# A change to a kernel

A Trainium2 kernel in Tile. Each change is traced through the code before it is run; then its result is given, and at the end why.

## The inputs

The reference program's inputs, by name, type and shape:

~~~text
L0_attn_a_batch: float32 [2, 2048, 256]
L0_attn_a_W_qkv: float32 [256, 768]
L0_attn_a_u_qkv: float32 [768]
L0_attn_a_sigma_qkv: float32 [1]
L0_attn_a_W_proj: float32 [256, 256]
L0_attn_a_u_proj: float32 [256]
L0_attn_a_sigma_proj: float32 [1]
L0_attn_b_W1: float32 [256, 256]
L0_attn_b_b1: float32 [256]
L0_attn_b_W2: float32 [16, 256]
L0_attn_b_b2: float32 [16]
L0_attn_b_W3: float32 [16, 256]
L0_attn_b_b3: float32 [16]
L0_attn_b_A: float32 [256, 16]
L0_ffn_gate_w: float32 [8, 256]
L0_ffn_gate_b: float32 [8]
L0_ffn_w1: float32 [8, 256, 256]
L0_ffn_b1: float32 [8, 256]
L0_ffn_w3: float32 [8, 256, 256]
L0_ffn_b3: float32 [8, 256]
L0_ffn_w2: float32 [8, 256, 256]
L0_ffn_b2: float32 [8, 256]
L0_ffn_ws1: float32 [512, 256]
L0_ffn_bs1: float32 [512]
L0_ffn_ws3: float32 [512, 256]
L0_ffn_bs3: float32 [512]
L0_ffn_ws2: float32 [256, 512]
L0_ffn_bs2: float32 [256]
~~~

## The kernel

This version passes the check below. Parts that the changes do not touch are left out, as marked.

~~~python
from contextlib import ExitStack
import concourse.bass as bass
import concourse.tile as tile
from concourse import mybir
from concourse._compat import with_exitstack
from concourse.masks import make_identity
F32 = mybir.dt.float32
BF16 = mybir.dt.bfloat16
I32 = mybir.dt.int32
AF = mybir.ActivationFunctionType
ALU = mybir.AluOpType
AX = mybir.AxisListType
PSUM = bass.MemoryType.PSUM
P = 128
D = 256
B = 2
N = 2048
H = 16
HD = 16
NG = 4
CH = 512
NB = CH // P
NCH = N // CH
TC = B * NCH
E = 8
TOPK = 2
SH = 512
NS = 16
NZ = D + 2 * NS
EPS = 1e-5
MASKED = -1e30
BLK = N // P
EB = (TOPK * N + E * (P - 1)) // P
WE = 3 * 2 * D
BE = 3 * D
XTS = 3
XNS = 4
FW = 8
WORDS = -(-EB // FW)
QTS = 6
KTS = NG * (NCH + 1)
LOW = -3e38
LAG = 3
@with_exitstack
def hybrid_block(
# ... lines 46 to 67 left out
):
    nc = tc.nc
    const = ctx.enter_context(tc.tile_pool(name="const", bufs=1))
    small = ctx.enter_context(tc.tile_pool(name="small", bufs=3))
    X = []
    for c in range(TC):
        t = const.tile([P, NB, D], F32, tag=f"x{c}", name=f"x{c}")
        X.append(t)
    def load_x(c):
        return X[c], x[c * CH:(c + 1) * CH, :].rearrange("(n p) d -> p n d", p=P)
    for c in range(2):
        nc.sync.dma_start(*load_x(c))
    ident = const.tile([P, P], F32, tag="ident", name="ident")
    make_identity(nc, ident)
    nhalf = const.tile([P, NB], F32, tag="nhalf", name="nhalf")
    nc.gpsimd.memset(nhalf, -0.5)
    def stat_steps(xc, nm, halves=False):
        st = small.tile([P, NB, 6], F32, tag="lnst", name=f"lnst_{nm}")
        mv = small.tile([P, NB, 2], F32, tag="lnmv", name=f"lnmv_{nm}")
        ve = small.tile([P, NB], F32, tag="lnve", name=f"lnve_{nm}")
        rs = small.tile([P, NB], F32, tag="lnrs", name=f"lnrs_{nm}")
        for i in range(NB):
            nc.vector.bn_stats(st[:, i, :], xc[:, i, :])
            nc.vector.bn_aggr(mv[:, i, :], st[:, i, :])
            if i == 1 and halves:
                yield 1
        nc.vector.tensor_scalar_add(ve, mv[:, :, 1], EPS)
        nc.gpsimd.tensor_tensor(rs, ve, nhalf, ALU.pow)
        yield 1
        return mv, rs
    def norm_steps(xc, xn, nm, stats=None, eng=None):
        mv, rs = stats or (yield from stat_steps(xc, nm))
        for i in range(NB):
            (eng or nc.vector).tensor_scalar(
                xn[:, i, :], xc[:, i, :], mv[:, i, 0:1], rs[:, i:i + 1], ALU.subtract, ALU.mult
            )
        yield 1
    def flip_steps(xn, xT, bank, nm):
        for d in range(2):
            ps = bank(f"flip_{nm}_{d}")
            for i in range(NB):
                nc.tensor.transpose(
                    ps[:, i * P:(i + 1) * P], xn[:, i, d * P:(d + 1) * P], ident
                )
            nc.scalar.copy(xT[:, d, :], ps)
            yield 1
    XS = [tc.dram_tile([EB * P, D], F32, name=f"xs{b}") for b in range(B)]
    YS = [tc.dram_tile([EB * P, D], F32, name=f"ys{b}") for b in range(B)]
    with tc.tile_pool(name="aw", bufs=1) as aw, ExitStack() as aw_ctx:
        maskq = aw.tile([P, CH], F32, tag="maskq", name="maskq")
        nc.gpsimd.memset(maskq, 0.0)
        nc.gpsimd.affine_select(
            out=maskq[:, CH - P:], in_=maskq[:, CH - P:], pattern=[[-1, P]],
            compare_op=ALU.is_ge, fill=MASKED, base=0, channel_multiplier=1,
        )
        junk = aw.tile([P, CH], BF16, tag="junk", name="junk")
        zeros = aw.tile([P, D], F32, tag="zeros", name="zeros")
        nc.gpsimd.memset(zeros, 0.0)
        later = [load_x(c) for c in range(2, TC)]
        later += [
            (t.rearrange("(p r) d -> p r d", p=P)[:, r, :], zeros) for t in XS for r in range(EB)
        ]
        heads = ident.rearrange("p (j r) -> p j r", r=32)
        kbias = aw.tile([P, 1], F32, tag="kbias", name="kbias")
        nc.vector.reduce_sum(kbias, heads[:, :, HD], axis=AX.X)
        qsel = aw.tile([P, 1], F32, tag="qsel", name="qsel")
        nc.vector.reduce_sum(qsel, heads[:, :, 0:HD], axis=AX.XY)
        nc.vector.tensor_scalar(qsel, qsel, HD ** -0.5, None, ALU.mult)
        nmax = []
        for i in range(2):
            t = aw.tile([P, NB, 32], F32, tag=f"nmax{i}", name=f"nmax{i}")
            nc.gpsimd.memset(t, 0.0)
            nmax.append(t)
        KT = []
        for i in range(KTS):
            t = aw.tile([P, CH], F32, tag=f"kT{i}", name=f"kT{i}")
            KT.append(t)
        V = []
        for c in range(NCH):
            t = aw.tile([P, NB, H, 32], F32, tag=f"v{c}", name=f"v{c}")
            V.append(t)
        ptp = aw_ctx.enter_context(tc.tile_pool(name="ptp", bufs=6))
        def wide(nm):
            return ptp.tile([P, 2, CH], F32, tag="pt", name=nm).rearrange("p a n -> p (a n)")
        def load_w(w_d, u_d, s_d, cols, nm):
            w = aw.tile([P, 2, cols], F32, tag=f"w_{nm}", name=f"w_{nm}")
            nc.scalar.dma_start(w, w_d.rearrange("(c p) n -> p c n", p=P))
            if cols > D:
                u = wide(f"u_{nm}")[:, 0:cols]
            else:
                u = aw.tile([P, cols], F32, tag="u", name=f"u_{nm}")
            nc.scalar.dma_start(u, u_d.partition_broadcast(P))
            sp = aw.tile([P, 1], F32, tag=f"sp_{nm}", name=f"sp_{nm}")
            nc.scalar.dma_start(sp, s_d.rearrange("a b -> (a b)").partition_broadcast(P))
            return w, u, sp
        loaded = load_w(wqkv, uqkv, sqkv, 3 * D, "qkv")
        w_qkv = loaded[0]
        ones = aw.tile([P, P], F32, tag="ones", name="ones")
        nc.gpsimd.memset(ones, 1.0)
        def spectral(w, u, sp, cols, nm, bank):
            n = cols // P
            v = aw.tile([P, 2], F32, tag=f"v_{nm}", name=f"v_{nm}")
            for c in range(2):
                nc.vector.tensor_tensor_reduce(
                    wide(f"t_{nm}_{c}")[:, 0:cols], w[:, c, :], u, 1.0, 0.0, ALU.mult, ALU.add, v[:, c:c + 1]
                )
            ps = bank(f"psr_{nm}")
            for m in range(n):
                for c in range(2):
                    nc.tensor.matmul(
                        ps[:, m:m + 1], w[:, c, m * P:(m + 1) * P], v[:, c:c + 1],
                        start=c == 0, stop=c == 1,
                    )
            r = aw.tile([P, n], F32, tag=f"r_{nm}", name=f"r_{nm}")
            nc.vector.tensor_copy(r, ps[:, 0:n])
            s = aw.tile([P, 2], F32, tag=f"s_{nm}", name=f"s_{nm}")
            nc.vector.tensor_mul(v, v, v)
            nc.vector.tensor_mul(r, r, r)
            nc.vector.reduce_sum(s[:, 0:1], v, axis=AX.X)
            nc.vector.reduce_sum(s[:, 1:2], r, axis=AX.X)
            ps = bank(f"pss_{nm}")
            nc.tensor.matmul(ps[:, 0:2], ones, s, start=True, stop=True)
            f = aw.tile([P, 1], F32, tag=f"f_{nm}", name=f"f_{nm}")
            ru = aw.tile([P, 1], F32, tag=f"ru_{nm}", name=f"ru_{nm}")
            nc.vector.reciprocal(f, ps[:, 0:1])
            nc.vector.tensor_mul(f, f, ps[:, 1:2])
            nc.gpsimd.tensor_tensor(ru, f, nhalf[:, 0:1], ALU.pow)
            nc.vector.tensor_mul(f, f, ru)
            nc.vector.reciprocal(f, f)
            nc.vector.tensor_mul(f, f, sp)
            return f
        with ExitStack() as ac:
            xnp = ac.enter_context(tc.tile_pool(name="xnp", bufs=1))
            xtp = ac.enter_context(tc.tile_pool(name="xtp", bufs=3))
            skp = ac.enter_context(tc.tile_pool(name="skp", bufs=2))
            qtp = ac.enter_context(tc.tile_pool(name="qtp", bufs=QTS))
            oap = ac.enter_context(tc.tile_pool(name="oap", bufs=2))
            otp = ac.enter_context(tc.tile_pool(name="otp", bufs=2))
            okp = ac.enter_context(tc.tile_pool(name="okp", bufs=1))
            ps_st = ac.enter_context(tc.tile_pool(name="ps_st", bufs=2, space=PSUM))
            ps_m = ac.enter_context(tc.tile_pool(name="ps_m", bufs=4, space=PSUM))
            xnT, kT, qT, otok = {}, {}, {}, {}
            factors, nk, stats = {}, [0], {}
            order = [[0, 1, 2, 3], [1, 2, 3, 0]]
            LAST = (1, 0)
            def bank(nm):
                return ps_m.tile([P, CH], F32, tag="mm", name=nm)
            def prepare(b, c, g):
                if g == 0:
                    xn = xnp.tile([P, NB, D], F32, tag="xn", name=f"xna_{b}_{c}")
                    yield from norm_steps(
                        X[b * NCH + c], xn, f"a{b}_{c}", stats.pop((b, c)), nc.gpsimd
                    )
                    t = xnT[b, c] = xtp.tile([P, 2, CH], F32, tag="xnT", name=f"xnTa_{b}_{c}")
                    yield from flip_steps(xn, t, bank, f"a{b}_{c}")
                ps = bank(f"psk_{b}_{g}_{c}")
                for d in range(2):
                    nc.tensor.matmul(
                        ps, w_qkv[:, d, g * P:(g + 1) * P], xnT[b, c][:, d, :],
                        start=d == 0, stop=d == 1,
                    )
                held = (b, c) == LAST
                qT[b, g, c] = qtp.tile(
                    [P, CH], F32, tag=f"qT{g}" if held else "qT", name=f"qT_{b}_{g}_{c}",
                    bufs=1 if held else QTS,
                )
                nc.scalar.activation(qT[b, g, c], ps, AF.Identity, scale=factors["q"])
                sk = skp.tile([P, CH], F32, tag="sk", name=f"sk_{b}_{g}_{c}")
                nc.scalar.activation(sk, ps, AF.Identity, scale=factors["k"])
                t = kT[b, g, c] = KT[nk[0] % KTS]
                if nk[0] < KTS:
                    nc.gpsimd.tensor_copy(t, kbias.to_broadcast([P, CH]))
                nk[0] += 1
                for j in range(4):
                    o = 32 * j + HD
                    nc.sync.dma_start(t[o - HD:o, :], sk[o:o + HD, :])
                yield
            def make_v(b, c, i):
                ps = bank(f"psv_{b}_{c}_{i}")
                for k in range(2):
                    for d in range(2):
# ... lines 249 to 253 left out
                nc.vector.tensor_scalar(
                    V[c][:, i:i + 2].rearrange("p n h r -> p (n h) r")[:, :, 0:HD],
                    ps.rearrange("p (n d) -> p n d", d=HD), factors["k"], None, ALU.mult,
                )
            class Maxima:
                def __init__(self, b, c, g):
                    self.unit, self.q = (b, c, g), qT[b, g, c]
                    self.part = small.tile(
                        [P, NB, 4, NCH], F32, tag="part", name=f"part_{b}_{g}_{c}"
                    )
                    self.full = [(kc, i) for kc in range(c) for i in range(NB)] + [(c, NB - 1)]
                    self.diag = [(c, i) for i in reversed(range(NB - 1))]
                    self.left = len(self.full) + len(self.diag)
                def pick(self, n):
                    self.left -= 1
                    for k, (_, i) in enumerate(self.diag):
                        if (i + 1) * P == n:
                            return self.diag.pop(k)
                    return self.full.pop(0) if self.full else self.diag.pop(0)
                def step(self, kc, i, j0):
                    b, c, g = self.unit
                    last = kc == c
                    n = (i + 1) * P if last else CH
                    pair = []
                    for j in range(j0, j0 + 2):
                        r = slice(32 * j, 32 * j + 32)
                        ps = bank(f"psm_{b}_{g}_{c}_{i}_{kc}_{j}")
                        nc.tensor.matmul(
                            ps[:, :n], self.q[r, i * P:(i + 1) * P], kT[b, g, kc][r, :n],
                            start=True, stop=True,
                        )
                        pair.append((j, ps))
                    for j, ps in pair:
                        m = self.part[:, i, j, kc:kc + 1]
                        if last:
# ... lines 289 to 291 left out
                            )
                        else:
                            nc.vector.reduce_max(m, ps[:, :n], axis=AX.X)
            def shift(b, c, g, part, t):
                nc.vector.tensor_reduce(
                    t[:, :, 0:4], part[:, :, :, 0:c + 1], AX.X, ALU.max, negate=True
                )
                tt = small.tile([P, NB * 32], F32, tag="nmt", name=f"nmt_{b}_{g}_{c}", bufs=2)
                nc.vector.transpose(tt, t.rearrange("p n r -> p (n r)"))
                rows = qT[b, g, c][HD::32, :].rearrange("j (n a t) -> j n a t", a=4, t=32)
                for a in range(4):
                    nc.sync.dma_start(
                        rows[:, :, a, :],
                        tt[32 * a:32 * a + 4, :].rearrange("j (n t) -> j n t", t=32),
                    )
            acc = {}
            def softmaxes(b, c, g):
                q = qT[b, g, c]
                for n, kb in enumerate([*range(NB * c, NB * (c + 1)), *range(NB * c)]):
                    diag = kb >= NB * c
                    off = (kb - NB * c) * P if diag else 0
                    ks = slice((kb % NB) * P, (kb % NB + 1) * P)
                    k = kT[b, g, kb // NB]
                    pts = []
                    for h in range(2):
                        st = ps_st.tile([P, 2, CH], F32, tag="st", name=f"st_{b}_{g}_{c}_{kb}_{h}")
                        for i in range(2):
                            r = slice(32 * (2 * h + i), 32 * (2 * h + i) + 32)
                            nc.tensor.matmul(
                                st[:, i, off:], k[r, ks], q[r, off:], start=True, stop=True
                            )
                        pt = ptp.tile([P, 2, CH], F32, tag="pt", name=f"pt_{b}_{g}_{c}_{kb}_{h}")
# ... lines 324 to 332 left out
            def values(b, c, g, n, kb, off, pts):
                o = bank(f"o_{b}_{g}_{c}_{kb}")
                for j in range(4):
                    nc.tensor.matmul(
                        o[32 * j:32 * j + 32, off:], V[kb // NB][:, kb % NB, 4 * g + j, :],
                        pts[j // 2][:, j % 2, off:], start=True, stop=True,
                    )
                if n == 0:
                    acc[b, c, g] = oap.tile([P, CH], F32, tag="oa", name=f"oa_{b}_{g}_{c}")
                    nc.scalar.copy(acc[b, c, g], o)
                else:
                    t = oap.tile([P, CH], F32, tag="op", name=f"op_{b}_{g}_{c}_{kb}", bufs=2)
# ... lines 345 to 347 left out
            def finish(b, c, g):
                ot = acc.pop((b, c, g))
                ps = bank(f"pso_{b}_{g}_{c}")
                for i in range(NB):
                    nc.tensor.transpose(ps[:, i * P:(i + 1) * P], ot[:, i * P:(i + 1) * P], ident)
                pv = ps.rearrange("p (m r) -> p m r", r=32)
                rc = small.tile([P, NB * 4], F32, tag="rc", name=f"rc_{b}_{g}_{c}")
                nc.vector.reciprocal(rc, pv[:, :, HD])
                if g == 0:
                    otok[b, c] = okp.tile([P, NB, NG, 4 * HD], F32, tag="otok", name=f"otok_{b}_{c}")
                nc.vector.tensor_tensor(
                    otok[b, c][:, :, g, :].rearrange("p n (j d) -> p n j d", d=HD),
                    pv[:, :, 0:HD].rearrange("p (n j) d -> p n j d", j=4),
                    rc.rearrange("p (n j) -> p n j", j=4).unsqueeze(3).to_broadcast([P, NB, 4, HD]),
                    ALU.mult,
                )
            def project(b, c, i, box):
                if i not in box:
                    tk = otok[b, c].rearrange("p n g e -> p n (g e)")
                    ps = bank(f"psf_{b}_{c}_{i}")
                    for k in range(2):
                        for d in range(2):
# ... lines 370 to 373 left out
                    box[i] = otp.tile([P, CH], F32, tag="oT", name=f"oT_{b}_{c}_{i}")
                    nc.scalar.copy(box[i], ps)
                    return
                pj = bank(f"psj_{b}_{c}_{i}")
                for k in range(2):
                    for d in range(2):
# ... lines 380 to 383 left out
                        )
                xs = X[b * NCH + c][:, i:i + 2, :].rearrange("p n d -> p (n d)")
                nc.vector.scalar_tensor_tensor(xs, pj, factors["p"], xs, ALU.mult, ALU.add)
            units = [(b, c, g) for b in range(B) for c in order[b] for g in range(NG)]
            def preparations(n):
                todo = [units[n + 1]] if n + 1 < len(units) else []
                todo = [u for u in todo if u[:2] != LAST]
                if units[n][:2] == (0, NCH - 1):
                    todo.append((*LAST, units[n][2]))
                return (
                    (s for u in todo for s in prepare(*u)),
                    sum(4 if u[2] == 0 else 1 for u in todo),
                )
            ahead = {}
            for n in range(len(units)):
                for u in ([units[n + 1]] if n + 1 < len(units) else []) + [
                    (*LAST, units[n][2])
                ] * (units[n][:2] == (0, NCH - 1)):
                    if u[2] == 0 and (u[:2] != LAST or n < NG * NCH):
                        ahead[n - 2] = u[:2]
            def statistics(b, c):
                stats[b, c] = yield from stat_steps(X[b * NCH + c], f"a{b}_{c}", True)
            def make_vs(b, c):
                todo = [(b, c, 0), (b, c, 2)] if (b, c) != LAST else []
                if b == LAST[0] and c == order[b][0]:
                    todo += [(*LAST, 0), (*LAST, 2)]
                for k, v in enumerate(todo):
                    after(k + 1, make_v, *v)
            tick = [0]
            due = []
            def after(k, fn, *args):
                due.append((tick[0] + k, fn, args))
            def proceed():
                tick[0] += 1
                now = [d for d in due if d[0] <= tick[0]]
                due[:] = [d for d in due if d[0] > tick[0]]
                for _, fn, args in now:
                    fn(*args)
            def count(c):
                return NB * (c + 1)
            ready, mx, sm, behind = {}, None, None, None
            nm, na = 0, 0
            ac.enter_context(tc.manual_schedule())
            for _ in statistics(*units[0][:2]):
                pass
            first = prepare(*units[0])
            for _ in range(3):
                next(first)
            f = factors["k"] = spectral(*loaded, 3 * D, "qkv", bank)
            factors["q"] = aw.tile([P, 1], F32, tag="fq", name="fq")
            nc.vector.tensor_mul(factors["q"], f, qsel)
            for _ in first:
                pass
            for t in V:
                nc.gpsimd.memset(t, 1.0)
            loaded = load_w(wproj, uproj, sproj, D, "proj")
            w_proj = loaded[0]
            coming, steps, stat = iter(()), 0, iter(())
            while na < len(units) or due or behind:
                cols, n_m = CH, CH
                run_a = na < len(units) and ready.get(na, tick[0] + 1) <= tick[0]
                run_m = nm < len(units) and nm - na < QTS - 1
                if run_a:
                    u = units[na]
                    if sm is None:
                        sm = softmaxes(*u)
                        left_a = count(u[1])
                        if u[2] == 0 and u[0] == 1:
                            make_vs(u[0], u[1])
                    done = count(u[1]) - left_a
                    cols = CH - done * P if done < NB else CH
                if run_m:
                    w = units[nm]
                    if mx is None:
                        for _ in coming:
                            pass
                        for _ in stat:
                            pass
                        mx = Maxima(*w)
                        coming, steps = preparations(nm)
                        if nm in ahead:
                            stat = statistics(*ahead[nm])
                        if w[2] == 0 and w[0] == 0:
                            after(mx.left - 1, make_v, w[0], w[1], 0)
                            after(mx.left, make_v, w[0], w[1], 2)
                    kc, i = mx.pick(cols)
                    n_m = (i + 1) * P if kc == w[1] else CH
                for h in range(2):
                    if run_a:
                        got = next(sm)
                    if run_m:
                        mx.step(kc, i, 2 - 2 * h)
                if behind:
                    values(*behind)
                    behind = None
                if run_a:
                    behind = (*u, *got)
                    left_a -= 1
                    if not left_a:
                        sm, na = None, na + 1
                        after(4, finish, *u)
                        if u[2] == NG - 1:
                            box = {}
                            for k, i in enumerate((0, 2, 0, 2)):
                                after(5 + k, project, u[0], u[1], i, box)
                if run_m:
                    small_set = n_m <= 256 or not run_a
                    if steps and (small_set or steps == 4 or mx.left <= steps + 1):
                        next(coming, None)
                        steps -= 1
                    elif small_set:
                        next(stat, None)
                    if nm == 1 and not mx.left:
                        factors["p"] = spectral(*loaded, D, "proj", bank)
                    if later:
                        nc.sync.dma_start(*later.pop(0))
                    if not mx.left:
                        shift(*w, mx.part, nmax[nm % 2])
                        ready[nm] = tick[0] + LAG
                        mx, nm = None, nm + 1
                proceed()
    fw = ctx.enter_context(tc.tile_pool(name="fw", bufs=1))
    cw = ctx.enter_context(tc.tile_pool(name="cw", bufs=1))
    ew = ctx.enter_context(tc.tile_pool(name="ew", bufs=3))
    rw = ctx.enter_context(tc.tile_pool(name="rw", bufs=2))
    ps_ab = ctx.enter_context(tc.tile_pool(name="ps_ab", bufs=4, space=PSUM))
    ps_y = ctx.enter_context(tc.tile_pool(name="ps_y", bufs=2, space=PSUM))
    ps_x = ctx.enter_context(tc.tile_pool(name="ps_x", bufs=2, space=PSUM))
    ctx.enter_context(tc.manual_schedule())
    def weight(src, shape, nm, eng):
        t = fw.tile(shape, F32, tag=nm, name=nm)
        eng.dma_start(t, src)
        return t
    def row(src, n, nm, eng):
        t = fw.tile([P, n], F32, tag=nm, name=nm)
        eng.dma_start(t, src.partition_broadcast(P))
        return t
    gw_s = weight(gw, [P, 2, E], "gw", nc.sync)
    gb_s = row(gb, E, "gb", nc.sync)
    ws1_s = weight(ws1, [P, 2, SH], "ws1", nc.sync)
    ws3_s = weight(ws3, [P, 2, SH], "ws3", nc.sync)
    bs1_s = weight(bs1, [P, 4], "bs1", nc.sync)
    bs3_s = weight(bs3, [P, 4], "bs3", nc.sync)
    bs2_s = row(bs2, D, "bs2", nc.sync)
    ws2_s = weight(ws2, [P, 4, D], "ws2", nc.sync)
    we_s = fw.tile([P, E * WE], F32, tag="we", name="we")
    for e in range(E):
        nc.sync.dma_start(we_s[:, e * WE:(e + 1) * WE], we[:, e, :])
    be_s = row(be, E * BE, "be", nc.sync)
    wz_s = weight(wz, [P, 2, NZ], "wz", nc.sync)
    bz_s = row(bz, NZ, "bz", nc.sync)
    before = fw.tile([P, E, E], F32, tag="before", name="before")
    nc.gpsimd.memset(before, 1.0)
# ... lines 537 to 540 left out
    tri = fw.tile([P, P], BF16, tag="tri", name="tri")
# ... lines 542 to 546 left out
    one = fw.tile([P, P], BF16, tag="one", name="one")
    nc.gpsimd.memset(one, 1.0)
    level = fw.tile([P, TOPK, E], F32, tag="level", name="level")
# ... lines 550 to 552 left out
    zero = fw.tile([P, E * BLK], BF16, tag="zero", name="zero")
    nc.gpsimd.memset(zero, 0.0)
    fill = fw.tile([P, E, BLK], F32, tag="fill", name="fill")
    for k in range(BLK):
        nc.gpsimd.memset(fill[:, :, k:k + 1], float(P * k))
    slot_j = fw.tile([1, WORDS * FW, E], F32, tag="slot_j", name="slot_j")
    for j in range(WORDS * FW):
        nc.gpsimd.memset(slot_j[:, j, :], float(j))
    place = fw.tile([1, WORDS, FW], F32, tag="place", name="place")
    for j in range(FW):
        nc.gpsimd.memset(place[:, :, j:j + 1], float(8 ** j))
    between = fw.tile([1, 1], F32, tag="between", name="between")
    def side_bank(nm):
        return ps_x.tile([P, CH], F32, tag="px", name=nm)
    scores, picks, sel, slots, gates, words = {}, {}, {}, {}, {}, {}
    xhat, xhatT = {}, {}
    live, held = [0], [0]
    added, mixed, sorted_, placed, joined, ran = set(), set(), set(), set(), set(), set()
    def feature_major(nm):
        while live[0] >= XTS:
            yield None
        live[0] += 1
        return cw.tile([P, 2, CH], F32, tag="xT", name=f"xT_{nm}", bufs=XTS)
    def token_major(nm):
        while held[0] >= XNS:
            yield None
        held[0] += 1
        return cw.tile([P, NB, D], F32, tag="xn", name=f"xn_{nm}", bufs=XNS)
    def normed(xc, xn, nm):
        st = small.tile([P, NB, 6], F32, tag="lnst", name=f"lnst_{nm}")
        mv = small.tile([P, NB, 2], F32, tag="lnmv", name=f"lnmv_{nm}")
        ve = small.tile([P, NB], F32, tag="lnve", name=f"lnve_{nm}")
        rs = small.tile([P, NB], F32, tag="lnrs", name=f"lnrs_{nm}")
# ... lines 586 to 594 left out
        for h in range(2):
            yield (0.75, 0, 0, 0)
            for i in range(2 * h, 2 * h + 2):
                nc.vector.tensor_scalar(
                    xn[:, i, :], xc[:, i, :], mv[:, i, 0:1], rs[:, i:i + 1],
                    ALU.subtract, ALU.mult,
                )
    def flipped(xn, xT, nm):
        yield (0, 1.2, 0.9, 0)
        for d in range(2):
            ps = side_bank(f"flip_{nm}_{d}")
            for i in range(NB):
                nc.tensor.transpose(
                    ps[:, i * P:(i + 1) * P], xn[:, i, d * P:(d + 1) * P], ident
                )
            nc.scalar.copy(xT[:, d, :], ps)
    def route(f, c):
        b, q = divmod(c, NCH)
        nm = f"{f}_{c}"
        while f == 1 and c not in mixed:
            yield None
        if q == 0:
            scores[f, b] = rw.tile([P, BLK, E], F32, tag="lg", name=f"lg_{f}_{b}", bufs=1)
            picks[f, b] = rw.tile([P, TOPK, BLK, E], F32, tag="pick", name=f"pick_{f}_{b}", bufs=1)
            sel[f, b] = rw.tile([P, E, BLK], BF16, tag="sel", name=f"sel_{f}_{b}", bufs=1)
        blk = slice(q * NB, (q + 1) * NB)
        xn = yield from token_major(f"f{nm}")
        yield from normed(X[c], xn, f"f{nm}")
        xhat[f, c] = xn
        yield (0, 0, 0, 2.4)
        nc.gpsimd.tensor_tensor(
            X[c], X[c], bs2_s.unsqueeze(1).to_broadcast([P, NB, D]), ALU.add
        )
        xT = yield from feature_major(f"f{nm}")
        yield from flipped(xn, xT, f"f{nm}")
        xhatT[f, c] = xT
        yield (0.2, 0, 1.8, 0)
# ... lines 632 to 639 left out
        nc.vector.tensor_tensor(
            lg, ps[:, :NB * E].rearrange("p (n e) -> p n e", e=E),
            gb_s.unsqueeze(1).to_broadcast([P, NB, E]), ALU.add,
        )
        yield (1.6, 0, 0, 0)
        ge = small.tile([P, NB, E, E], F32, tag="ge", name=f"ge_{nm}", bufs=2)
        nc.vector.tensor_tensor(
            ge, lg.unsqueeze(2).to_broadcast([P, NB, E, E]),
            lg.unsqueeze(3).to_broadcast([P, NB, E, E]), ALU.is_ge,
        )
        nc.vector.tensor_tensor(
            ge, ge, before.unsqueeze(1).to_broadcast([P, NB, E, E]), ALU.mult
        )
        up = small.tile([P, NB, E], F32, tag="rup", name=f"rup_{nm}", bufs=2)
        dn = small.tile([P, NB, E], F32, tag="rdn", name=f"rdn_{nm}", bufs=2)
# ... lines 655 to 659 left out
        for k in range(TOPK):
            nc.vector.tensor_tensor(
                pk[:, k, blk, :], up, level[:, k, :].unsqueeze(1).to_broadcast([P, NB, E]),
                ALU.is_equal,
            )
# ... lines 665 to 668 left out
    def sort(f, b):
        nm = f"{f}_{b}"
        s = sel[f, b].rearrange("p e n -> p (e n)")
        yield (0.8, 0, 0, 0)
        run = rw.tile([P, E * BLK], BF16, tag="run", name=f"run_{nm}", bufs=1)
# ... lines 674 to 677 left out
        n = E * BLK
        nc.tensor.matmul(ps[:, 0:n], tri, s, start=True, stop=False)
        nc.tensor.matmul(ps[:, 0:n], one, run, start=False, stop=True)
        nc.tensor.matmul(
            ps[:, n:n + E], one, run.rearrange("p (e n) -> p e n", e=E)[:, :, 0],
            start=True, stop=True,
        )
        u = rw.tile([P, E + 1], F32, tag="u", name=f"u_{nm}", bufs=1)
# ... lines 686 to 688 left out
        cnt = rw.tile([P, E], F32, tag="cnt", name=f"cnt_{nm}", bufs=1)
        nc.vector.tensor_tensor(cnt, u[:, 1:], u[:, 0:E], ALU.subtract)
        over = rw.tile([P, E, BLK], F32, tag="over", name=f"over_{nm}", bufs=1)
        nc.vector.tensor_tensor(
            over, cnt.unsqueeze(2).to_broadcast([P, E, BLK]), fill, ALU.is_gt
        )
        nbl = rw.tile([P, E], F32, tag="nbl", name=f"nbl_{nm}", bufs=1)
        nc.vector.reduce_sum(nbl, over, axis=AX.X)
        ex = rw.tile([P, E, E], F32, tag="ex", name=f"ex_{nm}", bufs=1)
        nc.vector.tensor_tensor(ex, before, nbl.unsqueeze(1).to_broadcast([P, E, E]), ALU.mult)
        yield (0.7, 0, 0, 0)
        base = rw.tile([P, E], F32, tag="base", name=f"base_{nm}", bufs=1)
        nc.vector.reduce_sum(base, ex, axis=AX.X)
        sh = rw.tile([P, E], F32, tag="sh", name=f"sh_{nm}", bufs=1)
        nc.vector.scalar_tensor_tensor(sh, base, float(P), u[:, 0:E], ALU.mult, ALU.subtract)
        pos = rw.tile([P, E, BLK], F32, tag="pos", name=f"pos_{nm}", bufs=1)
        nc.vector.tensor_tensor(
            pos, ps[:, 0:n].rearrange("p (e n) -> p e n", e=E),
            sh.unsqueeze(2).to_broadcast([P, E, BLK]), ALU.add,
        )
        yield (1.2, 0, 0, 0)
        at = rw.tile([P, TOPK, BLK], F32, tag="at", name=f"at_{nm}", bufs=1)
        pr = rw.tile([P, BLK, E], F32, tag="pr", name=f"pr_{nm}", bufs=1)
        slots[f, b] = rw.tile([P, TOPK, BLK], I32, tag="slot", name=f"slot_{nm}")
# ... lines 713 to 721 left out
        past = rw.tile([1, WORDS * FW, E], F32, tag="past", name=f"past_{nm}", bufs=1)
        nc.vector.tensor_tensor(
            past, slot_j, base[0:1].unsqueeze(1).to_broadcast([1, WORDS * FW, E]), ALU.is_ge
        )
        who = rw.tile([1, WORDS, FW], F32, tag="who", name=f"who_{nm}", bufs=1)
# ... lines 727 to 729 left out
        wf = rw.tile([1, WORDS], F32, tag="wf", name=f"wf_{nm}", bufs=1)
        nc.vector.reduce_sum(wf, who, axis=AX.X)
        words[f, b] = rw.tile([1, WORDS], I32, tag="words", name=f"words_{nm}")
        nc.vector.tensor_copy(words[f, b], wf)
    def weigh(f, b):
        nm = f"{f}_{b}"
        lg = scores[f, b]
        yield (0.6, 0.4, 0, 0)
        m = rw.tile([P, BLK], F32, tag="m", name=f"m_{nm}", bufs=1)
        nc.vector.reduce_max(m, lg, axis=AX.X)
        nc.vector.tensor_tensor(lg, lg, m.unsqueeze(2).to_broadcast([P, BLK, E]), ALU.subtract)
        nc.scalar.activation(lg, lg, AF.Exp)
        yield (1.5, 0, 0, 0)
        nc.vector.reduce_sum(m, lg, axis=AX.X)
        nc.vector.reciprocal(m, m)
        g = gates[f, b] = rw.tile([P, TOPK, BLK], F32, tag="gate", name=f"gate_{nm}")
        pr = rw.tile([P, BLK, E], F32, tag="prg", name=f"prg_{nm}", bufs=1)
        for k in range(TOPK):
            nc.vector.tensor_tensor(pr, picks[f, b][:, k], lg, ALU.mult)
            nc.vector.reduce_sum(g[:, k, :], pr, axis=AX.X)
        nc.vector.tensor_tensor(g, g, m.unsqueeze(1).to_broadcast([P, TOPK, BLK]), ALU.mult)
    def scatter(f, b):
        while (f, b) not in sorted_:
            yield None
        for c in range(NCH):
            for i in range(NB):
                for k in range(TOPK):
                    yield (0, 0, 0, 1.3)
                    n = c * NB + i
                    ins = nc.gpsimd.indirect_dma_start(
                        out=XS[b], out_offset=bass.IndirectOffsetOnAxis(
                            ap=slots[f, b][:, k, n:n + 1], axis=0
                        ),
                        in_=xhat[f, b * NCH + c][:, i, :], in_offset=None,
                    )
                    tc.declare_no_dep(ins.ins, group=f"sc{f}_{b}", reason="the slots differ")
# ... lines 766 to 771 left out
    def combine(f, c):
        b, q = divmod(c, NCH)
        while (f, b) not in ran:
            yield None
        got = {}
        for i in range(NB + 1):
            if i < NB:
                n = q * NB + i
                for k in range(TOPK):
                    yield (0, 0, 0, 1.3)
                    y = ew.tile([P, D], F32, tag="yg", name=f"yg_{f}_{c}_{i}_{k}", bufs=4)
                    nc.gpsimd.indirect_dma_start(
                        out=y, out_offset=None, in_=YS[b],
                        in_offset=bass.IndirectOffsetOnAxis(
                            ap=slots[f, b][:, k, n:n + 1], axis=0
                        ),
                    )
                    got[i, k] = y
            elif q == NCH - 1:
                yield (0, 0, 0, 1.5)
            if i > 0:
                yield (1.0, 0, 0, 0)
                n = q * NB + i - 1
                for k in range(TOPK):
                    nc.vector.scalar_tensor_tensor(
                        X[c][:, i - 1, :], got.pop((i - 1, k)), gates[f, b][:, k, n:n + 1],
                        X[c][:, i - 1, :], ALU.mult, ALU.add,
                    )
        if f == 0:
            joined.add(c)
            return
        while (f, c) not in added:
            yield None
        nc.sync.dma_start(
            out[c * CH:(c + 1) * CH, :].rearrange("(n p) d -> p n d", p=P), X[c]
        )
    def mixer(c):
# ... lines 809 to 811 left out
        xn = yield from token_major(f"b{c}")
# ... lines 813 to 815 left out
        z = cw.tile([P, NB, NZ], F32, tag="z", name=f"z_{c}")
# ... lines 817 to 828 left out
        t = cw.tile([P, NB, D], F32, tag="spt", name=f"spt_{c}")
        u = cw.tile([P, NB, D], F32, tag="spu", name=f"spu_{c}")
# ... lines 831 to 835 left out
        bcm = small.tile([P, NB, NS], F32, tag="bcm", name=f"bcm_{c}", bufs=2)
        bc = small.tile([P, NB], F32, tag="bc", name=f"bc_{c}", bufs=2)
# ... lines 838 to 857 left out
    def shared(f, c):
        nm = f"{f}_{c}"
        xT = xhatT.pop((f, c))
        h = []
        for i in range(4):
            cs = slice(i * P, (i + 1) * P)
            t = cw.tile([P, CH], F32, tag="hsh", name=f"hsh_{nm}_{i}", bufs=4)
            for w, side in ((ws1_s, 0), (ws3_s, 1)):
                ps = ps_ab.tile([P, CH], F32, tag="ab", name=f"s{side}_{nm}_{i}")
# ... lines 867 to 879 left out
        for n in range(NB // 2):
            ps = ps_y.tile([P, 2, D], F32, tag="py", name=f"sy_{nm}_{n}")
# ... lines 882 to 894 left out
    def routed(f, b):
        xs, turned, h, reg = {}, {}, {}, {}
        nm = f"{f}_{b}"
# ... lines 898 to 907 left out
        def expert(j, eng):
            return (ws[eng][j // FW] >> (3 * (j % FW))) & (E - 1)
        def load(j):
            if j < EB and j not in xs:
                xs[j] = ew.tile([P, D], F32, tag="xs", name=f"xs_{nm}_{j}", bufs=4)
                nc.sync.dma_start(xs[j], XS[b][j * P:(j + 1) * P, :])
        def turn(i):
# ... lines 915 to 917 left out
            ps = ps_ab.tile([P, 2, D], F32, tag="ab", name=f"tr_{nm}_{i}")
# ... lines 919 to 923 left out
            turned[i] = ew.tile([P, 2, D], F32, tag="turned", name=f"turned_{nm}_{i}", bufs=3)
            a, z = halves[0][1], halves[-1][1] + 1
            nc.scalar.copy(turned[i][:, a:z, :], ps[:, a:z, :])
        def up(j):
# ... lines 928 to 931 left out
            ps = ps_ab.tile([P, CH], F32, tag="ab", name=f"eu_{nm}_{j}")
# ... lines 933 to 938 left out
            a = ew.tile([P, CH], F32, tag="ea", name=f"ea_{nm}_{j}", bufs=2)
            nc.vector.tensor_add(a, ps, be_s[:, bass.ds(o, CH)])
            t = ew.tile([P, D], F32, tag="es", name=f"es_{nm}_{j}", bufs=3)
            nc.scalar.activation(t, a[:, 0:D], AF.Silu)
            h[j] = (t, a)
        def gate(j):
            if j < EB:
                t, a = h[j]
                nc.vector.tensor_tensor(t, t, a[:, D:], ALU.mult)
                h[j] = t
        def down(j):
# ... lines 950 to 953 left out
            ps = ps_y.tile([P, CH], F32, tag="py", name=f"ed_{nm}_{j}")
# ... lines 955 to 961 left out
            y = ew.tile([P, D], F32, tag="ey", name=f"ey_{nm}_{j}", bufs=2)
# ... lines 963 to 988 left out
    def chunks(b):
        return range(b * NCH, (b + 1) * NCH)
    def routing():
        for f, b in rows:
            for c in chunks(b):
                yield from route(f, c)
            yield from sort(f, b)
            yield from weigh(f, b)
    def moving():
        yield from scatter(0, 0)
        yield from scatter(0, 1)
        for f, b in rows[:2]:
            for c in chunks(b):
                yield from combine(f, c)
            yield from scatter(1, b)
        for c in range(TC):
            yield from combine(1, c)
    def mixing():
        for c in range(TC):
            yield from mixer(c)
    free = [0.0] * 4
    LEAD = (1.7, 1.3, 0.0, 2.7)
    AHEAD = (1.5, 1.5, 0.2, 2.7)
# ... lines 1012 to 1042 left out
    todo = list(rows)
# ... lines 1044 to 1046 left out
    while sides or todo or shares or mains:
        if "share" not in mains:
            fit = [s for s in shares if s in xhatT]
            wait = "experts" in mains or (todo and todo[0] in placed)
            if fit and (live[0] >= XTS or not wait):
                shares.remove(fit[0])
                mains["share"] = shared(*fit[0])
# ... lines 1054 to 1074 left out
    def rows(w):
        return w.reshape(w.shape[0] // P, P, w.shape[1]).transpose(1, 0, 2)
    def per_expert(w):
        wt = w.transpose(0, 2, 1)
        return wt.reshape(E, wt.shape[1] // P, P, wt.shape[2]).transpose(2, 0, 1, 3)
    w1, w3, w2 = (per_expert(a[f"ffn_{k}"]) for k in ("w1", "w3", "w2"))
    def joined(w):
        q, k, v = (w[..., i * D:(i + 1) * D] for i in range(3))
        qk = np.stack([t.reshape(*t.shape[:-1], H, HD) for t in (q, k)], axis=-2)
        return np.concatenate([qk.reshape(*w.shape[:-1], 2 * D), v], axis=-1)
# ... lines 1085 to 1107 left out
def kernel(**inputs):
# ... lines 1109 to 1113 left out
    for name, a in _laid_out(inputs).items():
        a = np.ascontiguousarray(a)
        arrays[f"in_{name}_dram"] = a
        args.append(
            nc.dram_tensor(
# ... lines 1119 to 1121 left out
    args.append(nc.dram_tensor("out_0_dram", (B * N, D), F32, kind="ExternalOutput").ap())
# ... lines 1123 to 1127 left out
~~~

## The check

Each version is built for the chip and then run in the instruction-level simulator with its race detector on. The run must end, and the outputs must be finite and agree with the reference within bounds. A version can fail by a data race, a semaphore race, a deadlock, NaN or inf, wrong values, a read of memory that it has not written, or a refusal by the build. The simulator fills memory that was never written with NaN and refuses most reads of bytes that still belong to an earlier tile. Tile gives a tile its slot at its first write; tiles of one tag take their slots in the order in which the code first writes them, while other ready work may be reordered; a deadlock over slots is found when the kernel is built.

## Change 1, to the kernel above

~~~diff
--- before.py
+++ after.py
@@ -39,6 +39,8 @@
 WORDS = -(-EB // FW)
 QTS = 6
 KTS = NG * (NCH + 1)
+KTE = 8
+EARLY = 8
 LOW = -3e38
 LAG = 3
 @with_exitstack
@@ -75,8 +77,9 @@
         X.append(t)
     def load_x(c):
         return X[c], x[c * CH:(c + 1) * CH, :].rearrange("(n p) d -> p n d", p=P)
-    for c in range(2):
-        nc.sync.dma_start(*load_x(c))
+    for h in range(2):
+        t, src = load_x(0)
+        nc.sync.dma_start(t[:, 2 * h:2 * h + 2, :], src[:, 2 * h:2 * h + 2, :])
     ident = const.tile([P, P], F32, tag="ident", name="ident")
     make_identity(nc, ident)
     nhalf = const.tile([P, NB], F32, tag="nhalf", name="nhalf")
@@ -114,6 +117,7 @@
     XS = [tc.dram_tile([EB * P, D], F32, name=f"xs{b}") for b in range(B)]
     YS = [tc.dram_tile([EB * P, D], F32, name=f"ys{b}") for b in range(B)]
     with tc.tile_pool(name="aw", bufs=1) as aw, ExitStack() as aw_ctx:
+        aw_ctx.enter_context(tc.manual_schedule())
         maskq = aw.tile([P, CH], F32, tag="maskq", name="maskq")
         nc.gpsimd.memset(maskq, 0.0)
         nc.gpsimd.affine_select(
@@ -141,6 +145,8 @@
         KT = []
         for i in range(KTS):
             t = aw.tile([P, CH], F32, tag=f"kT{i}", name=f"kT{i}")
+            if i < KTE:
+                nc.gpsimd.tensor_copy(t, kbias.to_broadcast([P, CH]))
             KT.append(t)
         V = []
         for c in range(NCH):
@@ -161,16 +167,18 @@
             nc.scalar.dma_start(sp, s_d.rearrange("a b -> (a b)").partition_broadcast(P))
             return w, u, sp
         loaded = load_w(wqkv, uqkv, sqkv, 3 * D, "qkv")
+        nc.scalar.dma_start(*load_x(1))
         w_qkv = loaded[0]
         ones = aw.tile([P, P], F32, tag="ones", name="ones")
         nc.gpsimd.memset(ones, 1.0)
-        def spectral(w, u, sp, cols, nm, bank):
+        def spectral(w, u, sp, cols, nm, bank, got):
             n = cols // P
             v = aw.tile([P, 2], F32, tag=f"v_{nm}", name=f"v_{nm}")
             for c in range(2):
                 nc.vector.tensor_tensor_reduce(
                     wide(f"t_{nm}_{c}")[:, 0:cols], w[:, c, :], u, 1.0, 0.0, ALU.mult, ALU.add, v[:, c:c + 1]
                 )
+            yield 1
             ps = bank(f"psr_{nm}")
             for m in range(n):
                 for c in range(2):
@@ -185,6 +193,7 @@
             nc.vector.tensor_mul(r, r, r)
             nc.vector.reduce_sum(s[:, 0:1], v, axis=AX.X)
             nc.vector.reduce_sum(s[:, 1:2], r, axis=AX.X)
+            yield 1
             ps = bank(f"pss_{nm}")
             nc.tensor.matmul(ps[:, 0:2], ones, s, start=True, stop=True)
             f = aw.tile([P, 1], F32, tag=f"f_{nm}", name=f"f_{nm}")
@@ -195,7 +204,8 @@
             nc.vector.tensor_mul(f, f, ru)
             nc.vector.reciprocal(f, f)
             nc.vector.tensor_mul(f, f, sp)
-            return f
+            got(f)
+            yield 1
         with ExitStack() as ac:
             xnp = ac.enter_context(tc.tile_pool(name="xnp", bufs=1))
             xtp = ac.enter_context(tc.tile_pool(name="xtp", bufs=3))
@@ -207,17 +217,14 @@
             ps_st = ac.enter_context(tc.tile_pool(name="ps_st", bufs=2, space=PSUM))
             ps_m = ac.enter_context(tc.tile_pool(name="ps_m", bufs=4, space=PSUM))
             xnT, kT, qT, otok = {}, {}, {}, {}
-            factors, nk, stats = {}, [0], {}
+            factors, nk, normed = {}, [0], {}
             order = [[0, 1, 2, 3], [1, 2, 3, 0]]
             LAST = (1, 0)
             def bank(nm):
                 return ps_m.tile([P, CH], F32, tag="mm", name=nm)
             def prepare(b, c, g):
                 if g == 0:
-                    xn = xnp.tile([P, NB, D], F32, tag="xn", name=f"xna_{b}_{c}")
-                    yield from norm_steps(
-                        X[b * NCH + c], xn, f"a{b}_{c}", stats.pop((b, c)), nc.gpsimd
-                    )
+                    xn = normed.pop((b, c))
                     t = xnT[b, c] = xtp.tile([P, 2, CH], F32, tag="xnT", name=f"xnTa_{b}_{c}")
                     yield from flip_steps(xn, t, bank, f"a{b}_{c}")
                 ps = bank(f"psk_{b}_{g}_{c}")
@@ -235,7 +242,7 @@
                 sk = skp.tile([P, CH], F32, tag="sk", name=f"sk_{b}_{g}_{c}")
                 nc.scalar.activation(sk, ps, AF.Identity, scale=factors["k"])
                 t = kT[b, g, c] = KT[nk[0] % KTS]
-                if nk[0] < KTS:
+                if KTE <= nk[0] < KTS:
                     nc.gpsimd.tensor_copy(t, kbias.to_broadcast([P, CH]))
                 nk[0] += 1
                 for j in range(4):
@@ -385,24 +392,32 @@
                 xs = X[b * NCH + c][:, i:i + 2, :].rearrange("p n d -> p (n d)")
                 nc.vector.scalar_tensor_tensor(xs, pj, factors["p"], xs, ALU.mult, ALU.add)
             units = [(b, c, g) for b in range(B) for c in order[b] for g in range(NG)]
+            def coming_to(n):
+                if n == EARLY:
+                    return []
+                k = n + 1 + (n < EARLY)
+                return units[k:k + 1]
             def preparations(n):
-                todo = [units[n + 1]] if n + 1 < len(units) else []
-                todo = [u for u in todo if u[:2] != LAST]
+                todo = [u for u in coming_to(n) if u[:2] != LAST]
                 if units[n][:2] == (0, NCH - 1):
                     todo.append((*LAST, units[n][2]))
                 return (
                     (s for u in todo for s in prepare(*u)),
-                    sum(4 if u[2] == 0 else 1 for u in todo),
+                    sum(3 if u[2] == 0 else 1 for u in todo),
                 )
             ahead = {}
             for n in range(len(units)):
-                for u in ([units[n + 1]] if n + 1 < len(units) else []) + [
-                    (*LAST, units[n][2])
-                ] * (units[n][:2] == (0, NCH - 1)):
+                for u in coming_to(n) + [(*LAST, units[n][2])] * (units[n][:2] == (0, NCH - 1)):
                     if u[2] == 0 and (u[:2] != LAST or n < NG * NCH):
                         ahead[n - 2] = u[:2]
             def statistics(b, c):
-                stats[b, c] = yield from stat_steps(X[b * NCH + c], f"a{b}_{c}", True)
+                s = yield from stat_steps(X[b * NCH + c], f"a{b}_{c}", True)
+                xn = normed[b, c] = xnp.tile([P, NB, D], F32, tag="xn", name=f"xna_{b}_{c}")
+                if not (b or c):
+                    next(sigma)
+                yield from norm_steps(
+                    X[b * NCH + c], xn, f"a{b}_{c}", s, nc.gpsimd if b or c else nc.vector
+                )
             def make_vs(b, c):
                 todo = [(b, c, 0), (b, c, 2)] if (b, c) != LAST else []
                 if b == LAST[0] and c == order[b][0]:
@@ -423,26 +438,32 @@
                 return NB * (c + 1)
             ready, mx, sm, behind = {}, None, None, None
             nm, na = 0, 0
-            ac.enter_context(tc.manual_schedule())
+            def scaled(f):
+                factors["k"] = f
+                factors["q"] = aw.tile([P, 1], F32, tag="fq", name="fq")
+                nc.vector.tensor_mul(factors["q"], f, qsel)
+            sigma = spectral(*loaded, 3 * D, "qkv", bank, scaled)
             for _ in statistics(*units[0][:2]):
                 pass
+            next(sigma)
             first = prepare(*units[0])
-            for _ in range(3):
-                next(first)
-            f = factors["k"] = spectral(*loaded, 3 * D, "qkv", bank)
-            factors["q"] = aw.tile([P, 1], F32, tag="fq", name="fq")
-            nc.vector.tensor_mul(factors["q"], f, qsel)
+            next(first)
+            for _ in sigma:
+                pass
             for _ in first:
+                pass
+            for _ in prepare(*units[1]):
                 pass
             for t in V:
                 nc.gpsimd.memset(t, 1.0)
             loaded = load_w(wproj, uproj, sproj, D, "proj")
             w_proj = loaded[0]
+            sigma = spectral(*loaded, D, "proj", bank, lambda f: factors.update(p=f))
             coming, steps, stat = iter(()), 0, iter(())
             while na < len(units) or due or behind:
                 cols, n_m = CH, CH
                 run_a = na < len(units) and ready.get(na, tick[0] + 1) <= tick[0]
-                run_m = nm < len(units) and nm - na < QTS - 1
+                run_m = nm < len(units) and nm - na < QTS - 1 - (nm < EARLY)
                 if run_a:
                     u = units[na]
                     if sm is None:
@@ -488,13 +509,13 @@
                                 after(5 + k, project, u[0], u[1], i, box)
                 if run_m:
                     small_set = n_m <= 256 or not run_a
-                    if steps and (small_set or steps == 4 or mx.left <= steps + 1):
+                    if steps and (small_set or steps == 3 or mx.left <= steps + 1):
                         next(coming, None)
                         steps -= 1
                     elif small_set:
                         next(stat, None)
-                    if nm == 1 and not mx.left:
-                        factors["p"] = spectral(*loaded, D, "proj", bank)
+                    if nm == 2:
+                        next(sigma, None)
                     if later:
                         nc.sync.dma_start(*later.pop(0))
                     if not mx.left:
~~~

### Trace

1. The hunks, in order.
- Constants: `KTE = 8`, `EARLY = 8`.
- `X[0]` loads in two halves on sync; `X[1]` moves to the scalar queue after the qkv weights.
- `tc.manual_schedule()` moves from `ac` to `aw_ctx`, so the setup is also in written order.
- `KT[0..7]` get `kbias` at setup; `prepare` fills only `KTE <= nk[0] < KTS`.
- `spectral` becomes a generator with three yields and a `got` callback; tags `pt`, `mm`, `v_`, `r_`, `s_`, `f_`, `ru_`.
- `prepare` takes a finished `xn` from `normed`; `statistics` now allocates tag `xn` (pool `xnp`, `bufs=1`) and normalises into it.
- `coming_to(n)` prepares two units ahead for n < 8, none at 8, one ahead after; `preparations` and `ahead` use it, a `g == 0` unit now counting 3 steps.
- The start-up sequence, the `run_m` bound, the `steps == 3` test and the proj `sigma` at `nm == 2`.

2. X loads. The halves `t[:, 0:2, :]` and `t[:, 2:4, :]` cover all four blocks of `X[0]`. `load_x(1)` writes all of `X[1]` before `statistics(0, 1)` is written at nm = 0. `later` starts at chunk 2. Every chunk has one load, and Tile supplies the waits on tracked tiles.

3. Are the first eight KT tiles filled before use? `reduce_sum(kbias, ...)` stands above the KT loop, so `kbias` is written before the copies. Indices 0..7 are filled there; 8..19 in `prepare`; 20 onward reuse tiles that already hold the bias rows. Each index below 20 is filled exactly once, before the four row DMAs of `sk`.

4. The `spectral` generator at start. `statistics(0, 0)` runs the stats, then `next(sigma)` (the two reduces into `v`), then the norm on VectorE. The second `next(sigma)` issues `psr`, `r`, `s`. `next(first)` does flip d = 0. The drain of `sigma` runs `pss` and calls `scaled`, setting `factors["k"]` and `factors["q"]`. Only then does `first` continue to flip d = 1 and the activations that read the factors. Every factor exists before its reader. `u_qkv` holds one of six `pt` slots and the two scratch tiles take two more, so there is room.

5. Proj factor. Unit 2 is `(0, 0, 2)`, with `mx.left` = 4, so `next(sigma, None)` runs four times at nm = 2, which covers the three parts; `factors["p"]` is set there. The first `project` follows the end of unit 3's softmax. The scratch takes two `pt` slots while at most four are live with the softmax tiles, and six exist. No shortage.

6. qT slots. Maxima and softmax both take 4(c+1) ticks per unit, with LAG 3. For c = 0, unit n's maxima start at tick 4n and its softmax at 4n + 6, so at tick 4n `na` is n − 2. Preparing n + 2 makes units n − 2..n + 2 live, five tiles. Even at the bound, nm − na ≤ 3 gives na..na + 5, six tiles for QTS = 6. At n = 8 nothing is prepared and the prepared units end at 9; with nm − na ≤ 4, units 4..9 are again six. It fits.

7. KT reuse. From n = 9 the order matches the earlier one: at n = 15, unit 16 is index 19 and LAST g = 3 is index 20, reusing `KT[0]`. The last reader of `(0, 0, 0)` there is unit 12's softmax, ticks 114 to 129, while unit 15's maxima start at tick 144. The overwrite is written after the last read.

8. The single `xn` slot: can a second `xn` be written before the first has been flipped? `ahead` for each `g == 0` unit:
- n = 2: `units[4]` = (0,1,0), so `ahead[0] = (0,1)`, flipped in `preparations(2)`.
- n = 6: `units[8]` = (0,2,0), so `ahead[4] = (0,2)`, flipped at 6.
- n = 11: k = 12, (0,3,0), so `ahead[9] = (0,3)`, flipped at 11.
- n = 12: `units[12][:2] == (0, NCH - 1)`, so `(1,0,0)` is added; g is 0 and 12 < 16, so `ahead[10] = (1,0)`, flipped at 12.
- n = 15: `units[16]`, so `ahead[13] = (1,1)`, flipped at 15.
The first two pairs close: write at 0, flip at 2; write at 4, flip at 6. The third and fourth overlap: (0,3) spans 9 to 11 and (1,0) spans 10 to 12.

9. The overlap traced. At nm = 9 `stat = statistics(0, 3)`. By the start of nm = 10, after `for _ in stat: pass`, it has finished: `xna_0_3` is written by GpSimd and kept in `normed[0, 3]`. Then `nm in ahead` makes `stat = statistics(1, 0)`. It ends no later than the drain at the start of nm = 11, which stands above `coming, steps = preparations(nm)`. That run executes `xnp.tile(... tag="xn" ...)` and the four GpSimd `tensor_scalar` writes into `xna_1_0`. Only afterwards does `preparations(11)` build `prepare(0, 3, 0)`, whose `normed.pop((0, 3))` and `nc.tensor.transpose(... xn[:, i, ...], ident)` are the last readers of `xna_0_3`.

10. Could another line free the slot sooner? `xnp` has `bufs=1`, both tiles share tag `xn`, and a tile is released only after all its accessors. The first write of `xna_1_0` therefore needs the transposes of `xna_0_3`, which stand later in the written order. `manual_schedule` is active through `aw_ctx`, so on each engine that order is not rearranged to bring them forward. Formerly `prepare` allocated `xn` and flipped it in the same generator; `ahead` drove only the statistics, in `small` tiles with `bufs=3`, so the overlap was harmless.

11. Does it also stall on the engines? The Trainium skill says the GpSimd queue is strict FIFO. GpSimd would stand at the `xna_1_0` write, and later GpSimd work, such as a `kbias` copy written after it, would stand behind. The `xna_1_0` write is a first write whose only slot is held by a tile with readers still to come. The wait has no earlier instruction to satisfy it, and the later transposes on PE likely need GpSimd work that stands behind it.

12. Weighing. The X loads, bias fill, factors, qT and KT rings all hold. The `xn` slot conflict between chunks (0,3) and (1,0) does not depend on timing: the drain at nm = 11 forces it on every schedule. The forecast is a deadlock over the `xn` slot, to be met when the kernel is built.

Verdict before the run: it deadlocks (chance of passing: 4 in 100).

### Result

The version deadlocked.

~~~text
DeadlockException: Deadlock detected!
Tile xna_1_0_3181 (needed by I-3182, InstTensorScalarPtr from kernel.py::104) is waiting for a slot of tag 'xn' of pool 'xnp' (bufs=1); all of that tag's slots are held by xna_0_3_2560.
Tile op_0_1_2_7_3283 (needed by I-3284, InstTensorCopy from kernel.py::352) is waiting for a slot of tag 'op' of pool 'oap' (bufs=2); all of that tag's slots are held by op_0_1_2_5_3214, op_0_1_2_6_3251.
If the tiles on a line above must be live at the same time, raise bufs= for their tag or give some of them another tag.
  line 1144, in kernel: with tile.TileContext(nc) as tc:
~~~

## Trying a fix

Step 9 found it: `xna_1_0_3181`, first written by I-3182 at line 104, waits for the one `xn` slot, held by `xna_0_3_2560`. The `op_0_1_2_7_3283` line likely follows from that stall. Chunk (1, 0) must be normalised after the flip at 11, before its own at 12.

~~~diff
--- before.py
+++ after.py
@@ -410,5 +410,5 @@
                 for u in coming_to(n) + [(*LAST, units[n][2])] * (units[n][:2] == (0, NCH - 1)):
                     if u[2] == 0 and (u[:2] != LAST or n < NG * NCH):
-                        ahead[n - 2] = u[:2]
+                        ahead[n - 1 - (u[:2] != LAST)] = u[:2]
             def statistics(b, c):
                 s = yield from stat_steps(X[b * NCH + c], f"a{b}_{c}", True)
~~~

`ahead[11]` becomes `(1, 0)`. During nm = 11 `stat` advances only once `steps` is 0, after both flips of (0, 3); the drain before unit 12 also empties `coming` first. Chunk (1, 0) is then ready for `preparations(12)`. Other entries keep 0, 4, 9, 13, 17 and 21, so no two chunks overlap. No tile is added, whereas a second `xn` buffer would cost 4 KiB per partition. A fault hidden behind this deadlock remains the main risk. Chance of passing: 88 in 100.

The patched version passed the check.

The run confirms that moving chunk (1, 0) one unit later removes the build deadlock and exposes no second fault in the simulator; the patched version was not run on a chip. It cures the fault and gives up one unit of lead for that chunk's statistics and normalisation; the rest of the change stays. The link from `op` to the stall was a guess at left-out lines.

## Why change 1 failed

A slot is held until the last accessor of its tile, so another tile's first write that precedes that accessor in the written order has to wait for it when its tag has no other slot, and where `manual_schedule` fixes the order on the write's engine this deadlocks if that accessor needs work that stands behind the write on that engine. The rule comes from the message and the code. In the passing kernel, `prepare` wrote and flipped `xn` in one generator, and the generators ran one after another.

On a chip. The build stops while the instructions are being ordered, so no program exists and nothing reaches a chip.

The trace in hindsight. Steps 8 to 10 decided it: the table of `ahead` entries, the drain at nm = 11 standing above `preparations(11)`, and the single `xn` slot. Recounted, the entries 0, 4, 9, 10 and 13 and the flips at 2, 6, 11, 12 and 15 are right, as are KT index 20 and ticks 114 to 129. Step 8's list is said to cover each `g == 0` unit but leaves out `ahead[17] = (1,2)` and `ahead[21] = (1,3)`, flipped at 19 and 23; neither overlaps another `xn`, so its conclusion stands. Step 5's count of four live softmax tiles rested on the left-out lines of `softmaxes`. The patched version's pass supports the closings of steps 2 to 7 in the simulator. Step 11's stall behind GpSimd is only likely from the `op` line.

To carry over. When a tile's first write moves into an earlier generator while its last reader stays put, tabulate write and release trips for every tile of that tag, including the extra units added out of sequence, and compare the overlap with `bufs`.
